# A change to a kernel

A Trainium2 kernel in raw Bass. Each change is traced through the code before it is run; then its result is given, and at the end why.

## The inputs

From the reference program:

~~~python
kernel_name = 'mk_lm_tower_d1_tok_ids512_r4_e1dd5a'
~~~

The reference program's inputs, by name, type and shape:

~~~text
x: int32 [16, 256]
L0_tok_pos_table: float32 [512, 128]
L0_tok_nest_table: float32 [16, 128]
L0_tok_seg_table: float32 [8, 128]
L0_tok_W: float32 [384, 128]
L0_attn_w_qkv: float32 [1536, 128]
L0_attn_w_out: float32 [128, 512]
L0_attn_b_out: float32 [128]
L0_attn_proj: float32 [64, 64]
L0_ffn_Wg: float32 [128, 8]
L0_ffn_bg: float32 [8]
L0_ffn_W1: float32 [8, 128, 512]
L0_ffn_b1: float32 [8, 512]
L0_ffn_W2: float32 [8, 512, 128]
L0_ffn_b2: float32 [8, 128]
~~~

## The kernel

This version passes the check below. Parts that the changes do not touch are left out, as marked.

~~~python
import struct
from contextlib import ExitStack
import concourse.bass as bass
from concourse import mybir
class Steps:
    def __init__(self, eng, sem):
        self.eng, self.sem, self.count = eng, sem, 0
    def done(self, instruction):
        self.add(instruction)
        self.wait()
    def add(self, instruction):
        instruction.then_inc(self.sem, 1)
        self.count += 1
        return self.count
    def until(self, count):
        self.eng.wait_ge(self.sem, count)
    def wait(self):
        self.eng.wait_ge(self.sem, self.count)
# ... lines 19 to 28 left out
def wait(eng, sem, count):
    if not isinstance(count, int) or count > 0:
        eng.wait_ge(sem, count)
def lm_tower_kernel(nc, x, pos_table, nest_table, seg_table, tok_w, w_qkv, w_out, b_out, proj,
# ... lines 33 to 40 left out
    AX = mybir.AxisListType
    B, S = x.shape
    P = 128
    D = tok_w.shape[1]
    SEQS = B
    TILES = B * S // P
    HEADS, DH = 8, 64
    HC = HEADS // 2
    HD = HEADS * DH
    NNEST, NSEG = nest_table.shape[0], seg_table.shape[0]
    E = w_gate.shape[1]
    E_BITS = (E - 1).bit_length()
    FF = w_one.shape[2]
    FC = FF // P
    TOP = 2
    LN_EPS, D_EPS, TOP_EPS = 1e-5, 1e-4, 0.01
    SLOT = 32
    PARTS = 3
# ... lines 59 to 62 left out
    FTILES = (CHOICES + E * (P - 1)) // P
    EMPTY = E * CAP
    EMPTIES = FTILES - CHOICES // P
    SLOTS = EMPTY + EMPTIES * P
    DX = D + E
    WEIGHT_AT, SECOND_AT, PLACE_AT = D + E, D + E + 1, D + E + 2
    ROW = PLACE_AT + E
# ... lines 70 to 73 left out
    L1 = SEQS - 2
    HEAD_SEQS = 2
    RING = 6
    GROUPS = -(-FTILES // RING)
    DIGITS = RING + 2
# ... lines 79 to 84 stand in the diff
    SUMMED = 2 * EARLY_SEQS
    SUMMED_BY = TOP * EARLY_SEQS * S // P + E
    assert EARLY < SUMMED_BY <= FTILES - 2 * RING and SUMMED_BY % 2 == 0
    JOINED = 3
    PLACED = FTILES - JOINED
    assert SUMMED_BY + 2 * RING <= PLACED
    def live(n, count=SEQS):
        return not isinstance(n, int) or 0 <= n < count
    def sequences(body):
        for p in range(-2, SEQS):
            body(p, p % 2, p // 2)
# ... lines 96 to 107 left out
    class EarlyTiles:
        def __init__(self, eng, body, groups=None, known=None):
            self.eng, self.body, self.groups, self.known = eng, body, groups, known
            self.next, self.experts = -2, None
        def load(self):
# ... lines 113 to 120 stand in the diff
            self.next = last
        def rest(self):
            self.until(EARLY)
    def slot_tiles(eng, body, groups=None, loops=SUMMED_BY // RING - EARLY // RING):
        def load(group):
            return load_experts(eng, groups, group)
# ... lines 127 to 130 left out
        for n in range(EARLY + loops * RING, FTILES + 2):
            if n % RING == 0 and n < FTILES:
                first = n
# ... lines 134 to 136 left out
    with ctx:
        def sb(name, shape, dt=f32):
# ... lines 139 to 143 left out
        ident = sb("ident", [P, P])
        before = sb("before", [P, P], bf16)
# ... lines 146 to 161 left out
        expert_at = sb("expert_at", [P, E + 1])
        token_id = sb("token_id", [P, TILES])
        tile_id = sb("tile_id", [P, FTILES])
# ... lines 165 to 181 left out
        b1_rows = sb("b1_rows", [E * FC, P])
        b1_T = sb("b1_T", [P, E * FC])
# ... lines 184 to 209 left out
        stats = sb("stats", [P, 2, 6])
# ... lines 211 to 223 left out
        stats2 = sb("stats2", [P, 2, 6])
# ... lines 225 to 234 left out
        next_row = sb("next_row", [P, E])
        row_at = sb("row_at", [P, 2, E])
        row_id = sb("row_id", [P, 3, 2, TOP], i32)
        tiles_to = sb("tiles_to", [P, E])
        shift_at = sb("shift_at", [P, 2 * E + 1])
        shift_by = sb("shift_by", [P, 2 * E])
        no_tiles = sb("no_tiles", [P, 2 * E])
        past = sb("past", [P, LISTED, 2 * E])
        past_by = sb("past_by", [P, LISTED, 2 * E])
        rows_of = sb("rows_of", [P, 2, E])
        rows_of_up = sb("rows_of_up", [P, 2, E], i32)
        tiles_by = sb("tiles_by", [P, 2, E], i32)
# ... lines 247 to 249 left out
        shared = sb("shared", [P, E])
# ... lines 251 to 253 left out
        expert_f = sb("expert_f", [P, LISTED])
        second_list = sb("second_list", [P, LATER])
        first_f = sb("first_f", [P, LISTED])
        tile_expert = sb("tile_expert", [P, GROUPS * RING + RING])
# ... lines 258 to 260 left out
        group_experts = sb("group_experts", [P, GROUPS], i32)
        tile_row = sb("tile_row", [P, FTILES], i32)
        pad_at = sb("pad_at", [P, E], i32)
        spent = qkv_rows[:, :, :].rearrange("p a c -> p (a c)")
        slot_rows = spent[:, 0:RING * ROW].rearrange("p (a r) -> p a r", a=RING)
# ... lines 266 to 288 left out
        ps_q = pb("ps_q", [P, HD])
        ps_k = pb("ps_k", [P, HD])
        ps_v = pb("ps_v", [P, HD])
        ps_qT = pb("ps_qT", [P, HD])
        ps_out = pb("ps_out", [P, 2, HD])
        ps_oy = pb("ps_oy", [P, HD])
# ... lines 295 to 302 stand in the diff
        ids_dram = nc.dram_tensor("ids_dram", [2, 2, B, P], bf16)
        slots_dram = nc.dram_tensor("slots_dram", [SLOTS, ROW], f32)
# ... lines 305 to 314 left out
        s_ffn_w = sem("ffn_weights_in")
# ... lines 316 to 318 left out
        s_vec = sem("vector_chain")
# ... lines 320 to 322 left out
        s_row_head, s_row = sem("first_rows_in"), sem("rows_in")
# ... lines 324 to 336 left out
        s_row_gap = sem("row_gaps_made")
        s_ones = sem("v_ones_made")
        s_hot = sem("one_hot_ready")
        s_emb = sem("embedding_done")
        s_st = sem("embedding_statistics_done")
        s_mom, s_norm, s_shift = sem("moments_ready"), sem("norm_scales_ready"), sem("second_shifts_ready")
        s_change = sem("one_hot_change_ready")
        s_q, s_k, s_v = sem("q_done"), sem("k_done"), sem("v_done")
        s_qs, s_ks = sem("q_shifted"), sem("k_shifted")
        s_kp, s_vo = sem("k_prime_ready"), sem("v_ready")
        s_c, s_cr = sem("context_done"), sem("context_ready")
        s_qT, s_qTr = sem("qT_done"), sem("qT_ready")
        s_o, s_or = sem("out_done"), sem("heads_out_ready")
        s_oT, s_oTr = sem("oT_done"), sem("oT_ready")
        s_y, s_h2 = sem("y_done"), sem("h2_ready")
        s_mom2 = sem("moments2_ready")
# ... lines 353 to 359 left out
        s_slots = [sem(f"rows_in_slots{a}") for a in range(2)]
        s_late = [sem(f"late_rows_in_slots{a}") for a in range(2)]
        s_b1_w = sem("b1_rows_in")
        s_w1, s_w2 = sem("w1_of_tile_ready"), sem("w2_of_tile_ready")
        s_b1, s_b1r = sem("b1_transposed"), sem("b1_ready")
        s_empty = sem("empty_rows_in_slots")
        s_tiles = sem("slot_tiles_known")
        s_groups = sem("group_experts_known")
        s_pad_at = sem("padding_places_known")
        s_pad = sem("padding_in_slots")
        s_slot = [sem(f"slot_rows_in{a}") for a in range(RING)]
# ... lines 371 to 387 left out
        EMB_DMAS, ATT_DMAS, FFN_DMAS, GATE_DMAS = 7, 4, E + 2, 3
# ... lines 389 to 421 left out
        def write_last(eng, c):
# ... lines 423 to 430 stand in the diff
            eng.dma_start(nest_rows[SLOT * r:SLOT * r + NNEST, :], nest_table[:, :]).then_inc(s_emb_w, 16)
            eng.dma_start(seg_rows[SLOT * r + NNEST:SLOT * r + NNEST + NSEG, :], seg_table[:, :]).then_inc(s_emb_w, 16)
        @block.sync
        def _(sp):
# ... lines 435 to 459 left out
            sp.dma_start(w1_all[:, :].rearrange("p (e f) -> p e f", e=E), w_one.rearrange("e d f -> d e f"))\
                .then_inc(s_ffn_w, 16)
            sp.dma_start(w2_all[:, :, FC * D:], b_two.rearrange("(o e) d -> o e d", o=1).to_broadcast([P, E, D]))\
                .then_inc(s_ffn_w, 16)
            for e in range(E):
                sp.dma_start(w2_all[:, e, 0:FC * D].rearrange("p (c d) -> p c d", c=FC),
                             w_two[e, :, :].rearrange("(c p) d -> p c d", p=P)).then_inc(s_ffn_w, 16)
            sp.wait_ge(s_pads, 1)
# ... lines 468 to 481 stand in the diff
                elif isinstance(n, int) and 0 <= n < PLACED:
# ... lines 483 to 488 left out
            early.load()
            for e in range(E):
# ... lines 491 to 497 stand in the diff
                sp.wait_ge(s_late[a], 16 * 2 * TOP * (SEQS - EARLY_SEQS) // 2)
# ... lines 499 to 506 left out
        def _(pool):
# ... lines 508 to 516 left out
            nc.gpsimd.memset(ln_eps[:, :], LN_EPS)
# ... lines 518 to 523 stand in the diff
                                    base=0, pattern=[[-1, P]], channel_multiplier=1).then_inc(s_ident, 1)
            for j in range(2):
                at = j * (HALF * S + P)
                nc.gpsimd.memset(row_of[:, at:at + P], -1.0).then_inc(s_row_gap, 1)
# ... lines 528 to 636 left out
            def place_y(n, a, i, experts):
                if not live(n, PLACED):
                    return
                if isinstance(n, int) and n == EARLY - 1:
                    pool.wait_ge(s_y_zero, 16 * TOP)
# ... lines 642 to 646 left out
            early = EarlyTiles(pool, place_y)
            early.load()
# ... lines 649 to 664 stand in the diff
        @block.scalar
        def _(act):
# ... lines 667 to 678 left out
            def table_low(n):
                act.wait_ge(s_tab_two, n + 1)
                nc.scalar.activation(qkv_table[0:SLOT, n, :], rest_two[:, n, :], ACT.Copy).then_inc(s_tab_out, 1)
# ... lines 682 to 710 left out
            def k_exp(t, b, a):
                act.wait_ge(s_ks, t + 1)
                nc.scalar.activation(k_prime[:, a, :], k_prime[:, a, :], ACT.Exp, scale=rstd[:, b, a:a + 1])\
                    .then_inc(s_kp, 1)
# ... lines 715 to 720 left out
            def qT_exp(t, a):
                act.wait_ge(s_qT, t + 1)
                wait(act, s_o, t - 1)
                nc.scalar.activation(qT[:, a, :, :], ps_qT[:, :], ACT.Exp).then_inc(s_qTr, 1)
            def context_copy(t, a):
                act.wait_ge(s_c, t + 1)
                nc.scalar.activation(context[0:DH, a, :, 0, :], ps_ctx[0:DH], ACT.Copy)
                nc.scalar.activation(context[DH:P, a, :, 1, :], ps_ctx[DH:P], ACT.Copy).then_inc(s_cr, 1)
            def oT_copy(t, a):
                act.wait_ge(s_oT, t + 1)
                nc.scalar.activation(oT[:, a, :, :], ps_oy[:, :], ACT.Copy).then_inc(s_oTr, 1)
            def y_copy(t):
                act.wait_ge(s_y, t + 1)
                nc.scalar.activation(h[:, t, :], ps_oy[:, 0:DX], ACT.Copy).then_inc(s_h2, 1)
# ... lines 735 to 740 left out
            def exps_of(p, a):
# ... lines 742 to 747 left out
            def row_places(p, a):
                act.wait_ge(s_mask, p + 1)
                for k in range(2):
# ... lines 751 to 787 stand in the diff
                    nc.scalar.activation(sT[:, (a + 1) % 2, :], ps_slot[:, 0:P], ACT.Copy).then_inc(s_sTr, 1)
# ... lines 789 to 795 left out
                if live(n - 2, FTILES):
                    b = (a - 2) % RING
                    act.wait_ge(s_yb, n - 1)
                    if live(n - 2 - RING, FTILES):
# ... lines 800 to 820 stand in the diff
            slot_tiles(act, slot_tile, groups=group_experts)
# ... lines 822 to 824 left out
        def _(dve):
# ... lines 826 to 856 left out
            def last_rest_of_qkv(n):
                dve.wait_ge(s_tab_mid, n + 1)
                nc.vector.tensor_tensor(rest_two[:, n, :], rest_one[0:SLOT, n, :], qkv_table[0:SLOT, n, :], ALU.subtract)\
                    .then_inc(s_tab_two, 1)
# ... lines 861 to 874 left out
            def hot(p):
                wait(dve, s_y, 2 * (p - HOTS) + 2)
                at = p * S if p < HALF else p * S + P
                nc.vector.tensor_scalar(one_hot[:, p % HOTS, :], row_of[:, at:at + P + S], table_id[:, 0:1], None,
                                        ALU.is_equal).then_inc(s_hot, 1)
            def embedding_stats(t):
                dve.wait_ge(s_emb, t + 1)
                nc.vector.bn_stats(stats[:, t % 2, :], ps_ln[:, 0:D]).then_inc(s_st, 1)
            def second_stats(p):
                dve.wait_ge(s_h2, 2 * p + 2)
                for j in range(2):
                    last = nc.vector.bn_stats(stats2[:, j, :], h[:, 2 * p + j, 0:D])
                return step.add(last)
            def moments_of(a, st, first, out_sem):
                for j in range(2):
                    last = nc.vector.bn_aggr(moments[:, a, first + j, :], st[:, j, :])
                last.then_inc(out_sem, 1)
            def head_max(t, ps, n, done_sem):
                dve.wait_ge(done_sem, t + 1)
                return step.add(nc.vector.tensor_reduce(qk_max[:, n, :], ps[:, :].rearrange("p (h f) -> p h f", h=HEADS),
                                                 AX.X, ALU.max))
# ... lines 896 to 901 left out
            def scale_q_max(t, a):
                dve.wait_ge(s_norm, t // 2 + 1)
                return step.add(nc.vector.tensor_scalar(q_max[:, :], qk_max[:, 0, :], rstd[:, t // 2 % 2, a:a + 1], None,
                                                        ALU.mult))
# ... lines 906 to 912 left out
            def invert(t):
                dve.wait_ge(s_o, t + 1)
                return step.add(nc.vector.reciprocal(d_inv[:, :].rearrange("p (r c) -> p r c", r=2), heads[:, :, :, DH]))
            def divide(t, a):
                nc.vector.tensor_tensor(
                    heads_out[:, a, :].rearrange("p (r c d) -> p r c d", r=2, c=HC), heads[:, :, :, 0:DH],
                    d_inv[:, :].rearrange("p (r c) -> p r c", r=2)[:, :, :, None].to_broadcast([P, 2, HC, DH]),
                    ALU.mult).then_inc(s_or, 1)
            def find_top(p):
                dve.wait_ge(s_lg, p + 1)
                for j in range(2):
                    last = nc.vector.max(top[:, j, :], logits[:, p % 2, j, :])
                return step.add(last)
            def find_top_ids(p):
                for j in range(2):
                    last = nc.vector.max_index(top_id[:, j, :], top[:, j, :], logits[:, p % 2, j, :])
                return step.add(last)
            def below_top(p):
                wait(dve, s_exps, p)
                nc.vector.tensor_tensor(below_second[:, :], top[:, :, 1], top[:, :, 0], ALU.subtract)
                nc.vector.tensor_tensor(below[:, :, :], logits[:, p % 2, :, :], top[:, :, 0:1].to_broadcast([P, 2, E]),
                                        ALU.subtract).then_inc(s_below, 1)
            def choose(p):
                wait(dve, s_row_at, p)
                return step.add(nc.vector.tensor_tensor(
                    chosen[:, :, :, :], expert_id[:, None, None, :].to_broadcast([P, 2, TOP, E]),
                    top_id[:, :, 0:TOP, None].to_broadcast([P, 2, TOP, E]), ALU.is_equal))
            def mark():
                nc.vector.tensor_tensor(mask[:, :, :], chosen[:, :, 0, :], chosen[:, :, 1, :], ALU.add)\
# ... lines 942 to 1040 stand in the diff
            def gates(p):
# ... lines 1042 to 1050 left out
            def shifts_of(to, starts, count):
                step.done(nc.vector.scalar_tensor_tensor(shift_at[:, 1:count + 1], to, -float(P), starts[:, 1:count + 1],
# ... lines 1053 to 1067 stand in the diff
                                                  digit[:, None, :].to_broadcast([P, count, RING]), ALU.mult))
                step.done(nc.vector.tensor_reduce(group_f[:, 0:count], digits[:, 0:count, :], AX.X, ALU.add))
                step.done(nc.vector.scalar_tensor_tensor(group_f[:, 0:count], by_group[:, first + 1:last + 1, 0],
                                                         float(E ** RING), group_f[:, 0:count], ALU.mult, ALU.add))
# ... lines 1072 to 1103 stand in the diff
                step.add(nc.vector.scalar_tensor_tensor(later_at[:, E:2 * E], shared[:, :], float(P), expert_at[:, 0:E],
# ... lines 1105 to 1144 left out
            def later_rows():
                step.wait()
                nc.vector.tensor_tensor(tile_row[:, EARLY:FTILES], first_f[:, 0:LATER], later_row[:, :], ALU.add)\
                    .then_inc(s_tiles, 1)
            def later_experts():
# ... lines 1150 to 1152 left out
                step.add(nc.vector.tensor_scalar(tile_expert[:, EARLY:FTILES], expert_f[:, 0:LATER], float(E - 1), None,
# ... lines 1154 to 1181 stand in the diff
                    wait(dve, s_down, n - 1)
# ... lines 1183 to 1212 left out
            def spread_out(n, expert):
                i, to = n - PLACED, joined_to[:, n - PLACED:n - PLACED + 1]
# ... lines 1215 to 1218 left out
                nc.vector.tensor_scalar(spread[i], token_at[:, :, :], to, None, ALU.is_equal).then_inc(s_spread, 1)
            def add_y(c, k):
                if k == 0:
                    dve.wait_ge(s_read[c], 16 * TOP)
                else:
                    dve.wait_ge(s_first, c + 1)
# ... lines 1225 to 1275 stand in the diff
            for k in range(TOP):
# ... lines 1277 to 1292 left out
        def _(pe):
# ... lines 1294 to 1429 left out
            def y_product(t, a):
# ... lines 1431 to 1434 left out
                for c in range(HC):
                    last = nc.tensor.matmul(ps_oy[:, 0:DX], oT[:, a, c, :], out_w[:, c, :], start=False, stop=(c == HC - 1))
# ... lines 1437 to 1445 stand in the diff
                nc.tensor.matmul(ranks[:, 2 * E:3 * E], ones[:, :], mask[:, 0, :], start=True, stop=False)
                nc.tensor.matmul(ranks[:, 2 * E:3 * E], ones[:, :], mask[:, 1, :], start=False, stop=True)\
                    .then_inc(s_rank, 1)
            def sequence(p, a, half):
                for j in range(2):
# ... lines 1451 to 1469 left out
                    if live(t + 1, TILES):
# ... lines 1471 to 1482 stand in the diff
                if live(n, FTILES):
                    pe.wait_ge(s_sTr, n + 1)
                    pe.wait_ge(s_w1, n + 1)
                    for half in range(2):
                        wait(pe, s_hid[half], n - 1)
# ... lines 1488 to 1502 left out
            def join(i):
# ... lines 1504 to 1506 left out
                for t in range(TILES - SUMMED):
                    last = nc.tensor.matmul(ps_joined[t // Y_TILES][:, t % Y_TILES * D:t % Y_TILES * D + D], spread[i][:, t, :],
                                            y[:, n % RING, :], start=(i == 0 and t % Y_TILES == 0),
# ... lines 1510 to 1529 stand in the diff
            for i in range(JOINED):
# ... lines 1531 to 1550 left out
~~~

## The check

Each version is built for the chip and then run in the instruction-level simulator with its race detector on. The run must end, and the outputs must be finite and agree with the reference within bounds. A version can fail by a data race, a semaphore race, a deadlock, NaN or inf, wrong values, a read of memory that it has not written, or a refusal by the build. The simulator fills memory that was never written with NaN and refuses most reads of bytes that still belong to an earlier tile. The race detector takes semaphore waits and drains, with what follows from them, as order. Queue order serves between TensorE's matmuls and transposes, except in the row-tile case below; on another engine it does not order a compute instruction's write after an earlier compute instruction's read, whatever the distance. It also counts as data races, when nothing orders them, two engines on one PSUM bank and 32-partition quadrant, reads included; two matmuls from different row tiles of one tiling mode into one bank and quadrant; and two Pool instructions in which different Q7 cores both read or both write the same 16 partitions, the cores being counted from each operand's start partition. A wait on an engine's compute instruction covers its earlier compute instructions. Most reads of SBUF or PSUM bytes last written under another tensor's name are refused, padding included.

## Change 1, to the kernel above

~~~diff
--- before.py
+++ after.py
@@ -79,6 +79,7 @@
     assert DIGITS * E_BITS <= 24
     EARLY_SEQS = L1 - 2
     EARLY = 6 * RING
+    FIRST = 2 * RING
     LATER = FTILES - EARLY
     LISTED = max(EARLY, LATER)
     assert TOP * EARLY_SEQS * S // P - E + 1 >= EARLY
@@ -113,8 +114,8 @@
             self.experts = load_experts(self.eng, self.groups, 0)
         def until(self, last):
             for n in range(self.next, last):
-                if n == EARLY - 2 and self.known is not None:
-                    self.eng.wait_ge(self.known, 2)
+                if n in (FIRST, EARLY - 2) and self.known is not None:
+                    self.eng.wait_ge(self.known, 2 if n == FIRST else 3)
                 if n == EARLY - 2 or (n > 0 and n % RING == 0):
                     self.experts = load_experts(self.eng, self.groups, max(n, 0) // RING)
                 self.body(n, n % RING, n // RING, self.experts(n - max(n, 0) // RING * RING))
@@ -295,8 +296,9 @@
         ps_ln = pb("ps_ln", [P, HD])
         ps_ctx = ps_qT[:, 0:HC * (DH + 1)].rearrange("p (c d) -> p c d", c=HC)
         heads = ps_out[:, :, 0:HC * (DH + 1)].rearrange("p r (c d) -> p r c d", c=HC)
-        ps_slot, ps_y = ps_qT, (ps_oy, ps_v)
+        ps_slot, ps_y = ps_ln, (ps_v, ps_oy)
         ps_b1 = ps_q[:, 0:E * FC]
+        ranks_at = ps_qT[:, HD - 3 * E:HD]
         BLOCKS = (range(FC - 1), range(FC - 1, FC))
         ps_joined = (ps_q, ps_k)
         ps_up = ((ps_q[:, :], ps_k[:, :]), (ps_out[:, 0, :], ps_out[:, 1, :]))
@@ -423,8 +425,6 @@
             eng.wait_ge(s_tot, c + 1)
             first = SUMMED + c * Y_TILES
             write(eng, first, first + Y_TILES, y_last[:, 0, c * Y_TILES:c * Y_TILES + Y_TILES, :])
-        def ranks_in(p):
-            return ps_ln[:, 0:3 * E] if p >= SEQS - 3 else ps_qT[:, HD - 3 * E:HD]
         def place_of(p, a):
             return 2 if p == SEQS - 1 else a
         def load_tables(eng, r):
@@ -468,14 +468,16 @@
             sp.dma_start(slots_dram[EMPTY:SLOTS, :].rearrange("(n p) r -> p n r", p=P), empty_rows[:, :, :])\
                 .then_inc(s_empty, 16)
             zero_last(sp)
-            sp.wait_ge(s_tiles, 1)
-            firsts = [sp.value_load(tile_row[0:1, n:n + 1], min_val=0, max_val=SLOTS - P) for n in range(RING)]
             for a in range(2):
                 sp.wait_ge(s_slots[a], 16 * 2 * TOP * EARLY_SEQS // 2)
+            sp.wait_ge(s_tiles, 1)
             for n in range(RING):
-                sp.dma_start(slot_rows[:, n, :], slots_dram[bass.ds(firsts[n], P), :]).then_inc(s_slot[n], 16)
+                at = sp.value_load(tile_row[0:1, n:n + 1], min_val=0, max_val=SLOTS - P)
+                sp.dma_start(slot_rows[:, n, :], slots_dram[bass.ds(at, P), :]).then_inc(s_slot[n], 16)
             def load_ahead(n, a, i, experts):
                 if live(n, FTILES) and live(n + RING, FTILES):
+                    if isinstance(n, int) and n == FIRST - RING:
+                        sp.wait_ge(s_tiles, 2)
                     sp.wait_ge(s_meta, n + 1)
                     at = sp.value_load(tile_row[0:1, span(n + RING, 1)], min_val=0, max_val=SLOTS - P)
                     sp.dma_start(slot_rows[:, a, :], slots_dram[bass.ds(at, P), :]).then_inc(s_slot[a], 16)
@@ -491,7 +493,7 @@
                 early.until(EARLY - RING - E + e)
                 pad(sp, e)
             early.until(EARLY - RING)
-            sp.wait_ge(s_tiles, 2)
+            sp.wait_ge(s_tiles, 3)
             sp.wait_ge(s_pad, 16 * E)
             sp.wait_ge(s_empty, 16)
             for a in range(2):
@@ -518,6 +520,9 @@
             nc.gpsimd.memset(zero[:, :], 0.0)
             nc.gpsimd.memset(minus_one[:, :], -1.0)
             nc.gpsimd.memset(top_eps[:, :], TOP_EPS)
+            nc.gpsimd.memset(tile_expert[:, :], 0.0)
+            nc.gpsimd.memset(shift_at[:, :], 0.0)
+            nc.gpsimd.memset(no_tiles[:, :], 0.0)
             nc.gpsimd.memset(one[:, :], 1.0)
             step.done(nc.gpsimd.memset(centre[:, :], -1.0 / D))
             nc.gpsimd.affine_select(out=centre[:, :], in_=centre[:, :], compare_op=ALU.not_equal, fill=1.0 - 1.0 / D,
@@ -649,16 +654,17 @@
             q = SEQS - 3
             weigh(q, q % 2)
             scatter(q, q % 2)
+            early.until(3)
             scale(SEQS, 0)
-            early.until(9)
+            early.until(12)
             weigh(SEQS - 2, 0)
             for n in range(2 * TOP):
-                early.until(9 + n)
+                early.until(13 + 2 * n)
                 scatter(SEQS - 2, 0, first=n, last=n + 1)
-            early.until(17)
+            early.until(20)
             weigh(SEQS - 1, 1)
             for n in range(2 * TOP):
-                early.until(17 + 2 * n)
+                early.until(21 + 2 * n)
                 scatter(SEQS - 1, 1, first=n, last=n + 1)
             early.rest()
             slot_tiles(pool, place_y)
@@ -751,37 +757,6 @@
                     last = nc.scalar.activation(rows[:, place_of(p, a), k, PLACE_AT:ROW], chosen[:, k, 1, :], ACT.Identity,
                                                 bias=token_id[:, 2 * p + k:2 * p + k + 1], scale=float(B * S))
                 last.then_inc(s_row_at, 1)
-            def sequence(p, a, half):
-                for j in range(2):
-                    t = 2 * p + j
-                    if live(p):
-                        context_copy(t, j)
-                    if j == 0 and live(p - 3):
-                        exps_of(p - 3, 1 - a)
-                    if p == -1 and j == 0:
-                        table_low(2)
-                    if live(t - 1, TILES):
-                        oT_copy(t - 1, 1 - j)
-                    if j == 1 and live(p - 2):
-                        wait(act, s_slots[a], 16 * 2 * TOP * (half - 1))
-                        normalize_second(p - 2, a)
-                    if live(t + 1, TILES):
-                        k_exp(t + 1, (p + j) % 2, 1 - j)
-                    if j == 0 and live(p - 3):
-                        row_places(p - 3, 1 - a)
-                    if live(t + 1, TILES):
-                        qT_exp(t + 1, 1 - j)
-                    if live(t + 2, TILES):
-                        v_copy(t + 2, p + 1, 1 - a, j)
-                    if live(t - 1, TILES):
-                        y_copy(t - 1)
-            act.wait_ge(s_ones, 3)
-            sequences(sequence)
-            exps_of(SEQS - 3, 1)
-            row_places(SEQS - 3, 1)
-            act.wait_ge(s_b1, 1)
-            nc.scalar.activation(b1_T[:, :], ps_b1, ACT.Copy).then_inc(s_b1r, 1)
-            act.wait_ge(s_b1r, 1)
             def slot_tile(n, a, i, experts):
                 if live(n + 1, FTILES):
                     act.wait_ge(s_sT, n + 2)
@@ -800,21 +775,55 @@
                         act.wait_ge(s_placed[b], 16 * (i if b == a - 2 else i - 1))
                     nc.scalar.activation(y[:, b, :], y_biased[:, b % 2, :], ACT.Copy,
                                          scale=slot_w[:, b, :]).then_inc(s_yr, 1)
-            act.wait_ge(s_groups, 1)
             early = EarlyTiles(act, slot_tile, group_experts, s_groups)
-            early.load()
+            def sequence(p, a, half):
+                for j in range(2):
+                    t = 2 * p + j
+                    if live(p):
+                        context_copy(t, j)
+                    if j == 0 and live(p - 3):
+                        exps_of(p - 3, 1 - a)
+                    if p == -1 and j == 0:
+                        table_low(2)
+                    if live(t - 1, TILES):
+                        oT_copy(t - 1, 1 - j)
+                    if t == TILES - 1:
+                        early.until(0)
+                    if j == 1 and live(p - 2):
+                        wait(act, s_slots[a], 16 * 2 * TOP * (half - 1))
+                        normalize_second(p - 2, a)
+                    if live(t + 1, TILES):
+                        k_exp(t + 1, (p + j) % 2, 1 - j)
+                    if j == 0 and live(p - 3):
+                        row_places(p - 3, 1 - a)
+                    if live(t + 1, TILES):
+                        qT_exp(t + 1, 1 - j)
+                    if live(t + 2, TILES):
+                        v_copy(t + 2, p + 1, 1 - a, j)
+                    if live(t - 1, TILES):
+                        y_copy(t - 1)
+                    if t == TILES - 2:
+                        act.wait_ge(s_b1, 1)
+                        nc.scalar.activation(b1_T[:, :], ps_b1, ACT.Copy).then_inc(s_b1r, 1)
+                        act.wait_ge(s_groups, 1)
+                        early.load()
+            act.wait_ge(s_ones, 3)
+            sequences(sequence)
+            early.until(1)
             oT_copy(TILES - 1, 1)
-            early.until(1)
+            early.until(2)
+            exps_of(SEQS - 3, 1)
+            row_places(SEQS - 3, 1)
             y_copy(TILES - 1)
-            early.until(2)
+            early.until(3)
             act.wait_ge(s_late[0], 16 * 2 * TOP)
             normalize_second(SEQS - 2, 0)
-            early.until(7)
+            early.until(9)
+            normalize_second(SEQS - 1, 1)
+            early.until(10)
             exps_of(SEQS - 2, 0)
             row_places(SEQS - 2, 0)
-            early.until(8)
-            normalize_second(SEQS - 1, 1)
-            early.until(14)
+            early.until(16)
             exps_of(SEQS - 1, 1)
             row_places(SEQS - 1, 1)
             early.rest()
@@ -942,99 +951,20 @@
                     .then_inc(s_mask, 1)
             def read_ranks(p):
                 dve.wait_ge(s_rank, p + 1)
-                return step.add(nc.vector.tensor_tensor(row_at[:, :, :], ranks_in(p)[:, 0:2 * E].rearrange("p (j e) -> p j e", j=2),
+                return step.add(nc.vector.tensor_tensor(row_at[:, :, :], ranks_at[:, 0:2 * E].rearrange("p (j e) -> p j e", j=2),
                                                  next_row[:, None, :].to_broadcast([P, 2, E]), ALU.add))
-            def move_next_row(p):
-                nc.vector.tensor_tensor(next_row[:, :], ranks_in(p)[:, 2 * E:3 * E], next_row[:, :], ALU.add)\
+            def move_next_row():
+                nc.vector.tensor_tensor(next_row[:, :], ranks_at[:, 2 * E:3 * E], next_row[:, :], ALU.add)\
                     .then_inc(s_rankr, 1)
             def rows_of_choices():
                 return step.add(nc.vector.tensor_tensor(chosen_at[:, :, :, :], chosen[:, :, :, :],
                                                  row_at[:, :, None, :].to_broadcast([P, 2, TOP, E]), ALU.mult))
             def give_rows(p, a):
                 nc.vector.tensor_reduce(row_id[:, place_of(p, a), :, :], chosen_at[:, :, :, :], AX.X, ALU.max).then_inc(s_id, 1)
-            def even(p, a):
-                t = 2 * p
-                more, q_more, choice = live(t + 1, TILES), live(t + 2, TILES), live(p - 3)
-                if more:
-                    k_found = head_max(t + 1, ps_k, 1, s_k)
-                    step.until(k_found)
-                    subtract_k_max(t + 1, 1)
-                if q_more:
-                    q_found = head_max(t + 2, ps_q, 0, s_q)
-                if choice:
-                    ranked = read_ranks(p - 3)
-                if q_more:
-                    step.until(q_found)
-                    q_found = scale_q_max(t + 2, 0)
-                if choice:
-                    step.until(ranked)
-                    move_next_row(p - 3)
-                    located = rows_of_choices()
-                if live(p):
-                    inverted = invert(t)
-                if q_more:
-                    step.until(q_found)
-                    subtract_q_max(t + 2, 0)
-                if choice:
-                    step.until(located)
-                    give_rows(p - 3, 1 - a)
-                if p + 2 == HEAD_SEQS:
-                    dve.wait_ge(s_row, 2 * 16 * PARTS)
-                if live(p + 2):
-                    hot(p + 2)
-                if live(p):
-                    step.until(inverted)
-                    divide(t, 0)
-            def odd(p, a):
-                t = 2 * p + 1
-                more, q_more, choice = live(t + 1, TILES), live(t + 2, TILES), live(p - 2)
-                if more:
-                    k_found = head_max(t + 1, ps_k, 1, s_k)
-                if choice:
-                    found = find_top(p - 2)
-                if more:
-                    step.until(k_found)
-                    subtract_k_max(t + 1, 0)
-                if choice:
-                    step.until(found)
-                    below_top(p - 2)
-                    named = find_top_ids(p - 2)
-                if q_more:
-                    q_found = head_max(t + 2, ps_q, 0, s_q)
-                if choice:
-                    step.until(named)
-                    chose = choose(p - 2)
-                if live(p + 2):
-                    embedding_stats(2 * p + 4)
-                if live(p - 1):
-                    second = second_stats(p - 1)
-                if q_more:
-                    step.until(q_found)
-                    q_found = scale_q_max(t + 2, 1)
-                if choice:
-                    step.until(chose)
-                    mark()
-                if live(p):
-                    inverted = invert(t)
-                if live(p + 2):
-                    embedding_stats(2 * p + 5)
-                if q_more:
-                    step.until(q_found)
-                    subtract_q_max(t + 2, 1)
-                wait(dve, s_norm, p + 1)
-                if live(p - 1):
-                    step.until(second)
-                    moments_of(a, stats2, 2, s_mom2)
-                if live(p + 2):
-                    dve.wait_ge(s_st, 2 * p + 6)
-                    moments_of(a, stats, 0, s_mom)
-                if live(p):
-                    step.until(inverted)
-                    divide(t, 1)
             def ranks(p, a):
                 read_ranks(p)
                 step.wait()
-                move_next_row(p)
+                move_next_row()
                 rows_of_choices()
                 step.wait()
                 give_rows(p, a)
@@ -1053,15 +983,6 @@
                                                          ALU.mult, ALU.add))
                 step.done(nc.vector.tensor_tensor(shift_by[:, 0:count], shift_at[:, 1:count + 1], shift_at[:, 0:count],
                                                   ALU.subtract))
-            def experts_of(to, lists, count):
-                at = (slice(None), slice(0, count), slice(0, lists))
-                shape = [P, count, lists]
-                step.done(nc.vector.tensor_tensor(past[at], to[:, None, :].to_broadcast(shape),
-                                                  tile_id[:, 0:count, None].to_broadcast(shape), ALU.is_le))
-                step.add(nc.vector.tensor_reduce(expert_f[:, 0:count], past[at], AX.X, ALU.add))
-                step.done(nc.vector.tensor_tensor(past_by[at], past[at],
-                                                  shift_by[:, None, 0:lists].to_broadcast(shape), ALU.mult))
-                step.done(nc.vector.tensor_reduce(first_f[:, 0:count], past_by[at], AX.X, ALU.add))
             def words_of(first, last):
                 count = last - first
                 step.done(nc.vector.tensor_tensor(digits[:, 0:count, :], by_group[:, first:last, :],
@@ -1072,32 +993,59 @@
                 nc.vector.scalar_tensor_tensor(group_experts[:, first:last], by_group[:, first + 1:last + 1, 1],
                                                float(E ** (RING + 1)), group_f[:, 0:count], ALU.mult, ALU.add)\
                     .then_inc(s_groups, 1)
-            def tiles_up_to(which):
-                step.done(nc.vector.tensor_tensor(rows_of[:, 0, :], next_row[:, :], expert_at[:, 0:E], ALU.subtract))
-                for n in which:
-                    step.add(nc.vector.tensor_scalar(rows_of_up[:, n, :], rows_of[:, 0, :], float(n * (P - 1)), None, ALU.add))
-                step.wait()
-                step.done(nc.vector.tensor_scalar(tiles_by[:, which.start:which.stop, :],
-                                                  rows_of_up[:, which.start:which.stop, :], P.bit_length() - 1, None,
-                                                  ALU.logical_shift_right))
-            def early_counts():
-                step.add(nc.vector.memset(tile_expert[:, :], 0.0))
-                step.add(nc.vector.memset(shift_at[:, :], 0.0))
-                step.add(nc.vector.memset(no_tiles[:, :], 0.0))
+            def next_step(last, instruction):
+                step.until(last)
+                return step.add(instruction)
+            def rows_of_early():
                 dve.wait_ge(s_rankr, EARLY_SEQS)
-                tiles_up_to(range(0, 2))
-                step.done(nc.vector.tensor_tensor_scan(tiles_to[:, :], tiles_by[:, 0, :], no_tiles[:, 0:E], 0.0,
-                                                       ALU.add, ALU.add))
+                return step.add(nc.vector.tensor_tensor(rows_of[:, 0, :], next_row[:, :], expert_at[:, 0:E], ALU.subtract))
+            def tiles_up(last):
+                step.until(last)
+                for n in range(2):
+                    last = step.add(nc.vector.tensor_scalar(rows_of_up[:, n, :], rows_of[:, 0, :], float(n * (P - 1)), None,
+                                                            ALU.add))
+                return last
+            def tiles_counted(last):
+                step.until(last)
+                return step.add(nc.vector.tensor_scalar(tiles_by[:, :, :], rows_of_up[:, :, :], P.bit_length() - 1, None,
+                                                        ALU.logical_shift_right))
+            def tiles_summed(last):
+                step.until(last)
+                step.add(nc.vector.tensor_copy(shared[:, :], tiles_by[:, 1, :]))
+                return step.add(nc.vector.tensor_tensor_scan(tiles_to[:, :], tiles_by[:, 0, :], no_tiles[:, 0:E], 0.0,
+                                                             ALU.add, ALU.add))
+            def early_shift_at(last):
+                step.until(last)
                 step.add(nc.vector.tensor_scalar(taken_to[:, :], tiles_to[:, :], float(EARLY), None, ALU.min))
-                step.add(nc.vector.tensor_copy(shared[:, :], tiles_by[:, 1, :]))
-                shifts_of(tiles_to[:, :], expert_at, E)
-            def early_tiles():
-                experts_of(tiles_to, E, EARLY)
-                nc.vector.scalar_tensor_tensor(tile_row[:, 0:EARLY], tile_id[:, 0:EARLY], float(P), first_f[:, 0:EARLY],
-                                               ALU.mult, ALU.add).then_inc(s_tiles, 1)
-            def early_words():
-                step.done(nc.vector.tensor_scalar(tile_expert[:, 0:EARLY], expert_f[:, 0:EARLY], float(E - 1), None, ALU.min))
-                words_of(0, EARLY // RING)
+                return step.add(nc.vector.scalar_tensor_tensor(shift_at[:, 1:E + 1], tiles_to[:, :], -float(P),
+                                                               expert_at[:, 1:E + 1], ALU.mult, ALU.add))
+            def early_shift_by(last):
+                step.until(last)
+                return step.add(nc.vector.tensor_tensor(shift_by[:, 0:E], shift_at[:, 1:E + 1], shift_at[:, 0:E],
+                                                        ALU.subtract))
+            def early_past(first, count):
+                shape = [P, count, E]
+                return step.add(nc.vector.tensor_tensor(past[:, first:first + count, 0:E],
+                                                        tiles_to[:, None, :].to_broadcast(shape),
+                                                        tile_id[:, first:first + count, None].to_broadcast(shape), ALU.is_le))
+            def early_past_by(last, first, count):
+                step.until(last)
+                return step.add(nc.vector.tensor_tensor(past_by[:, first:first + count, 0:E], past[:, first:first + count, 0:E],
+                                                        shift_by[:, None, 0:E].to_broadcast([P, count, E]), ALU.mult))
+            def early_experts(first, count):
+                return step.add(nc.vector.tensor_reduce(expert_f[:, first:first + count], past[:, first:first + count, 0:E],
+                                                        AX.X, ALU.add))
+            def early_firsts(last, first, count):
+                step.until(last)
+                return step.add(nc.vector.tensor_reduce(first_f[:, first:first + count], past_by[:, first:first + count, 0:E],
+                                                        AX.X, ALU.add))
+            def early_rows(last, first, count):
+                step.until(last)
+                nc.vector.scalar_tensor_tensor(tile_row[:, first:first + count], tile_id[:, first:first + count], float(P),
+                                               first_f[:, first:first + count], ALU.mult, ALU.add).then_inc(s_tiles, 1)
+            def early_words(first, count):
+                at = slice(first * RING, first * RING + count)
+                step.done(nc.vector.tensor_scalar(tile_expert[:, at], expert_f[:, at], float(E - 1), None, ALU.min))
             def taken_by_early():
                 step.add(nc.vector.tensor_copy(taken[:, 0:1], taken_to[:, 0:1]))
                 step.add(nc.vector.tensor_copy(later_at[:, 2 * E:2 * E + 1], expert_at[:, E:E + 1]))
@@ -1154,28 +1102,8 @@
                                                  ALU.min))
             def later_words():
                 step.wait()
-                dve.wait_ge(s_groups, 1)
+                dve.wait_ge(s_groups, 2)
                 words_of(EARLY // RING - 1, GROUPS)
-            def sequence(p, a, half):
-                even(p, a)
-                if p == -1:
-                    last_rest_of_qkv(2)
-                if p == L1:
-                    early_counts()
-                if p == L1 + 1:
-                    early_words()
-                    dve.wait_ge(s_groups, 1)
-                    early.load()
-                odd(p, a)
-                if p == L1:
-                    early_tiles()
-            dve.wait_ge(s_row_gap, 2)
-            dve.wait_ge(s_row_head, 16 * PARTS)
-            early = EarlyTiles(dve, None, group_experts, s_groups)
-            sequences(sequence)
-            dve.wait_ge(s_groups, 1)
-            dve.wait_ge(s_ffn_w, 16 * FFN_DMAS)
-            dve.wait_ge(s_b1r, 1)
             def slot_tile(n, a, i, experts):
                 if live(n, FTILES):
                     dve.wait_ge(s_up[1], n + 1)
@@ -1225,51 +1153,181 @@
                 at = slice(c * Y_TILES, c * Y_TILES + Y_TILES)
                 nc.vector.tensor_tensor(h[:, at, 0:D], h[:, at, 0:D], y_sum[:, k, at, :], ALU.add)\
                     .then_inc(s_first if k == 0 else s_sum, 1)
-            early.body = slot_tile
+            def even(p, a):
+                t = 2 * p
+                more, q_more, choice = live(t + 1, TILES), live(t + 2, TILES), live(p - 3)
+                if more:
+                    k_found = head_max(t + 1, ps_k, 1, s_k)
+                    step.until(k_found)
+                    subtract_k_max(t + 1, 1)
+                if q_more:
+                    q_found = head_max(t + 2, ps_q, 0, s_q)
+                if choice:
+                    ranked = read_ranks(p - 3)
+                if q_more:
+                    step.until(q_found)
+                    q_found = scale_q_max(t + 2, 0)
+                if choice:
+                    step.until(ranked)
+                    move_next_row()
+                    located = rows_of_choices()
+                if p == L1:
+                    listed = rows_of_early()
+                if live(p):
+                    inverted = invert(t)
+                if q_more:
+                    step.until(q_found)
+                    subtract_q_max(t + 2, 0)
+                if p == L1:
+                    listed = tiles_up(listed)
+                if choice:
+                    step.until(located)
+                    give_rows(p - 3, 1 - a)
+                if p + 2 == HEAD_SEQS:
+                    dve.wait_ge(s_row, 2 * 16 * PARTS)
+                if live(p + 2):
+                    hot(p + 2)
+                if p == L1:
+                    listed = tiles_counted(listed)
+                if live(p):
+                    step.until(inverted)
+                    divide(t, 0)
+                if p == L1:
+                    tiles_summed(listed)
+            def odd(p, a):
+                t = 2 * p + 1
+                more, q_more, choice = live(t + 1, TILES), live(t + 2, TILES), live(p - 2)
+                first = step.count
+                if more:
+                    k_found = head_max(t + 1, ps_k, 1, s_k)
+                if p == L1:
+                    listed = early_shift_at(first)
+                if choice:
+                    found = find_top(p - 2)
+                if more:
+                    step.until(k_found)
+                    subtract_k_max(t + 1, 0)
+                if p == L1:
+                    listed = early_shift_by(listed)
+                    early_past(0, FIRST + 2)
+                if choice:
+                    step.until(found)
+                    below_top(p - 2)
+                    named = find_top_ids(p - 2)
+                if q_more:
+                    q_found = head_max(t + 2, ps_q, 0, s_q)
+                if p == L1:
+                    listed = early_past_by(named, 0, FIRST + 2)
+                if choice:
+                    step.until(named)
+                    chose = choose(p - 2)
+                if live(p + 2):
+                    embedding_stats(2 * p + 4)
+                if live(p - 1):
+                    second = second_stats(p - 1)
+                if q_more:
+                    step.until(q_found)
+                    q_found = scale_q_max(t + 2, 1)
+                if p == L1:
+                    listed = early_firsts(listed, 0, FIRST + 2)
+                if choice:
+                    step.until(chose)
+                    mark()
+                if live(p):
+                    inverted = invert(t)
+                if live(p + 2):
+                    embedding_stats(2 * p + 5)
+                if q_more:
+                    step.until(q_found)
+                    subtract_q_max(t + 2, 1)
+                if p == L1:
+                    early_rows(listed, 0, FIRST)
+                    early_experts(0, FIRST + 2)
+                wait(dve, s_norm, p + 1)
+                if live(p - 1):
+                    step.until(second)
+                    moments_of(a, stats2, 2, s_mom2)
+                if live(p + 2):
+                    dve.wait_ge(s_st, 2 * p + 6)
+                    moments_of(a, stats, 0, s_mom)
+                if live(p):
+                    step.until(inverted)
+                    divide(t, 1)
+            early = EarlyTiles(dve, slot_tile, group_experts, s_groups)
+            def sequence(p, a, half):
+                even(p, a)
+                if p == -1:
+                    last_rest_of_qkv(2)
+                if p == L1 + 1:
+                    early_words(0, FIRST + 2)
+                    words_of(0, FIRST // RING)
+                    dve.wait_ge(s_groups, 1)
+                    early.load()
+                    dve.wait_ge(s_ffn_w, 16 * FFN_DMAS)
+                    early.until(0)
+                odd(p, a)
+            dve.wait_ge(s_row_gap, 2)
+            dve.wait_ge(s_row_head, 16 * PARTS)
+            sequences(sequence)
+            dve.wait_ge(s_b1r, 1)
+            late, lates = FIRST, EARLY - FIRST
             early.until(2)
             ranks(SEQS - 3, 1)
             early.until(3)
+            listed = early_past(late, lates)
+            early_experts_after = listed
+            early.until(4)
+            listed = early_past_by(listed, late, lates)
+            step.until(early_experts_after)
+            early_experts(late, lates)
+            early.until(5)
+            listed = early_firsts(listed, late, lates)
+            early_rows(listed, late, lates)
+            early.until(6)
+            early_words(late // RING, lates)
+            words_of(FIRST // RING, EARLY // RING)
+            early.until(7)
             second_stats(SEQS - 1)
             step.wait()
             moments_of(0, stats2, 2, s_mom2)
-            early.until(4)
+            early.until(8)
             taken_by_early()
-            early.until(5)
             left_of_early()
-            early.until(6)
+            early.until(9)
             gates(SEQS - 2)
-            early.until(9)
+            early.until(12)
             ranks(SEQS - 2, 0)
-            early.until(11)
+            early.until(14)
             first_later_rows()
-            early.until(13)
+            early.until(15)
             gates(SEQS - 1)
-            early.until(16)
+            early.until(18)
             ranks(SEQS - 1, 1)
-            early.until(18)
+            early.until(20)
             all_rows()
-            early.until(19)
+            early.until(21)
             step.wait()
             rows_up()
-            early.until(20)
+            early.until(22)
             step.wait()
             later_counts()
-            early.until(21)
+            early.until(23)
             step.wait()
             shifts_of(later_to[:, :], later_at, 2 * E)
-            early.until(22)
+            early.until(24)
             lists_past()
-            early.until(23)
+            early.until(25)
             shifts_past()
-            early.until(24)
+            early.until(27)
             shift_sums()
-            early.until(25)
+            early.until(28)
             later_rows()
+            early.until(29)
             list_numbers()
-            early.until(26)
+            early.until(30)
             step.wait()
             later_experts()
-            early.until(27)
+            early.until(32)
             later_words()
             early.rest()
             slot_tiles(dve, slot_tile, groups=group_experts)
@@ -1437,9 +1495,8 @@
                 last.then_inc(s_y, 1)
             def rank_product(p):
                 pe.wait_ge(s_mask, p + 1)
-                if p < SEQS - 3:
-                    pe.wait_ge(s_cr, 2 * (p + 3) + 1)
-                ranks = ranks_in(p)
+                pe.wait_ge(s_cr, min(2 * (p + 3) + 1, TILES))
+                ranks = ranks_at
                 nc.tensor.matmul(ranks[:, 0:E], before[:, :], mask[:, 0, :], start=True, stop=True)
                 nc.tensor.matmul(ranks[:, E:2 * E], before[:, :], mask[:, 1, :], start=True, stop=False)
                 nc.tensor.matmul(ranks[:, E:2 * E], ones[:, :], mask[:, 0, :], start=False, stop=True)
@@ -1471,12 +1528,21 @@
                         q_transpose(t + 1, 1 - j)
                     if p == -1:
                         v_product(t + 2, 1 - a, j)
+                    if t == TILES - 2:
+                        b1_transpose()
+                    if t == TILES - 1:
+                        early.until(0)
                     if live(t - 1, TILES):
                         y_product(t - 1, 1 - j)
-            sequences(sequence)
+            def b1_transpose():
+                pe.wait_ge(s_b1_w, 16)
+                pe.wait_ge(s_qs, TILES)
+                nc.tensor.transpose(ps_b1, b1_rows[:, :], ident[0:E * FC, 0:E * FC]).then_inc(s_b1, 1)
             def slot_tile(n, a, i, experts):
                 if live(n + 1, FTILES):
                     b = (a + 1) % RING
+                    if isinstance(n, int) and n == -1:
+                        pe.wait_ge(s_st, TILES)
                     pe.wait_ge(s_slot[b], 16 * (i + 1 if b == a + 1 else i + 2))
                     wait(pe, s_sTr, n + 1)
                     nc.tensor.transpose(ps_slot[:, 0:P], slot_rows[:, b, 0:D], idn).then_inc(s_sT, 1)
@@ -1510,20 +1576,21 @@
                                             stop=(i == JOINED - 1 and t % Y_TILES == Y_TILES - 1), skip_group_check=True)
                     if i == JOINED - 1 and t % Y_TILES == Y_TILES - 1:
                         last.then_inc(s_joined, 1)
-            pe.wait_ge(s_b1_w, 16)
-            nc.tensor.transpose(ps_b1, b1_rows[:, :], ident[0:E * FC, 0:E * FC]).then_inc(s_b1, 1)
             early = EarlyTiles(pe, slot_tile)
             early.load()
+            sequences(sequence)
+            pe.wait_ge(s_b1r, 1)
+            pe.wait_ge(s_ks, TILES)
+            early.until(1)
             o_transpose(TILES - 1, 1)
-            early.until(0)
-            pe.wait_ge(s_b1r, 1)
-            early.until(1)
+            pe.wait_ge(s_or, TILES)
+            early.until(2)
             y_product(TILES - 1, 1)
             rank_product(SEQS - 3)
             pe.wait_ge(s_h2, TILES)
-            early.until(8)
+            early.until(11)
             rank_product(SEQS - 2)
-            early.until(15)
+            early.until(17)
             rank_product(SEQS - 1)
             early.rest()
             slot_tiles(pe, slot_tile)
~~~

### Trace

1. Hunks in order.
- `FIRST = 2 * RING` = 12; EARLY stays 36.
- `EarlyTiles.until` waits `known` at n = 12 (count 2) and n = 34 (count 3).
- PSUM: `ps_slot` moves from ps_qT to ps_ln, `ps_y` becomes (ps_v, ps_oy), and the ranks of every sequence sit in the end of ps_qT.
- SP waits on s_slots before s_tiles, on s_tiles 2 at n = 6, and on 3 before the late rows.
- Pool gains memsets of tile_expert, shift_at and no_tiles; its scatters move.
- ACT: the b1 copy, `early.load` and n = -2, -1 move into the last sequence; the tail is reordered and its own `wait_ge(s_b1r, 1)` goes.
- DVE: the early list is spread through `even`/`odd` of p = L1 for tiles 0..13; tiles 12..35 are listed in the tail; tail places move.
- PE: b1_transpose and n = -2, -1 move into the last sequence; new waits on s_st, s_ks, s_or; rank_product waits on s_cr for all p.

2. Early list, p = L1 = SEQS-2. In `even`, `move_next_row` has done sequence SEQS-5, so s_rankr = SEQS-4 = EARLY_SEQS, which is what `rows_of_early` waits for. `tiles_up`, `tiles_counted` and `tiles_summed` each start with `step.until(last)`. `odd` takes `first = step.count`, which includes the scan, so `early_shift_at(first)` sees tiles_to. `early_shift_by` waits for shift_at. `early_past(0, 14)` reads tiles_to, already waited for. `early_past_by(named, ...)` waits for find_top_ids, issued after both shift_by and past. `early_firsts` waits for past_by, and `early_rows` for the sums. Closed.

3. Is `early_experts(0, 14)` finished when `early_words` reads expert_f? `even(L1+1)` runs `step.until(k_found)` on a later count, which covers it. Closed there.

4. Who writes the zeros? shift_at[:, 0], no_tiles and tile_expert[36..] now come from Pool. These memsets stand before `step.done(... centre ...)`, and the s_row_gap increments come later. DVE's sequences start behind `wait_ge(s_row_gap, 2)`. That closes both the uninitialised read and the cross-engine order.

5. Are the words complete? words_of(0, 2) reads groups 0, 1 and the first two digits of group 2, tiles 12 and 13. `early_words(0, FIRST + 2)` fills exactly 14. words_of(2, 6) reads 12..37; 12..35 come from `early_words(2, 24)`, and 36, 37 are zeros. Group 5 is reloaded at n = 34 after count 3, before digits 36 and 37 are wanted two tiles ahead.

6. Can `later_words` now overwrite group 5 under a reader? It moved from before n = 27 to before n = 32, while the loads stand at n = 30. DVE's n = 31 waits `s_up[1]` at 32; PE's up product of 31 waits s_sTr 32, which ACT signals in its call 30, after its load. DVE's own load is covered by the `step.done` waits inside words_of. Columns 2..5 written earlier are different bytes from the columns 0, 1 being read. Closed.

7. tile_row on SP. load_ahead(n) reads column n+6: n = 5 reads 11, and n = 6 reads 12 after s_tiles 2. That increment is issued by DVE after its n = 4, and DVE's n = 4 needs only tiles already loaded. Count 3 is made before DVE's n = 28, and SP asks for it after n = 29. No cycle here.

8. PSUM ps_ln. The first slot transpose is at PE's n = -1 in the last sequence. `pe.wait_ge(s_st, TILES)` covers every printed read of ps_ln, by bn_stats; the last is issued in odd(SEQS-3). Later reuse waits on s_sTr. Ranks have left ps_ln, so no DVE read meets it.

9. ps_qT. rank_product(SEQS-3) waits s_cr min(2*SEQS+1, TILES) = TILES, so the last context copy is done. The next product waits on s_mask, and `mark` for the next sequence follows `ranks`, whose reads are waited for by step. Two engines do not meet there.

10. ps_q and ps_k. b1_transpose waits s_qs TILES, reached in odd(SEQS-2). PE then waits s_b1r and s_ks TILES before n = 0. Could n = 0 write ps_out, whose heads DVE still divides? The line choosing from ps_up is left out; the waits s_hid at n-1 show reuse after two tiles. With the pair chosen by n parity, n = 0 uses ps_q/ps_k and n = 1 uses ps_out, after `pe.wait_ge(s_or, TILES)`. The printed waits fit that pairing exactly, and nothing printed contradicts it.

11. ps_y. y of tile 0 goes to ps_v, whose last copy the context product had to wait for. y of tile 1 goes to ps_oy, in n = 2, after `pe.wait_ge(s_h2, TILES)`. The old file placed the same wait before its n = 1 with ps_oy first, which agrees with y(n-1) in call n.

12. Removed ACT wait. b1_T is written and later read as bias by ACT itself; queue order is not enough. ACT's first hidden activation waits for PE's up product of tile 0, and PE passed `pe.wait_ge(s_b1r, 1)` before it. The transitive order closes it; n = -1 touches only sT.

13. Deadlock within the last sequence. ACT waits s_groups 1 at t = TILES-2 after y_copy. DVE reaches words_of after even(SEQS-1), which needs s_k, s_o of TILES-2 and ranks of SEQS-4 (s_cr TILES-1); ACT's context copy has already given the last. ACT's n = -1 needs PE's transpose, which needs SP's rows (s_tiles 1 from odd(L1), scatters through SEQS-5). PE's b1 wait was met earlier. odd(SEQS-1) needs exps and places of SEQS-4, issued by ACT in j = 0. It closes.

14. Deadlock in the tail. ACT n = 0 needs PE n = 0, which comes before o_transpose; DVE finishes divide(TILES-1) before its n = 0. PE's h2 wait needs ACT's y_copy after n = 1, and PE's n = 1 precedes it. Pool's scale follows y of 2 (about ACT call 4), and ACT needs it only after call 8; DVE gives its moments after n = 6. gates(SEQS-2) after DVE 8, exps after ACT 9, rank after PE 10, ranks after DVE 11, weigh after y of 11: each producer is earlier. For SEQS-1: 14, 15, 16, 17, 19. The last scatter follows y of 26, before tile 36 is wanted in PE's call 35.

15. `taken_by_early()` is now followed directly by `left_of_early()`. Does the latter read copies not waited for? Its body is left out. No `step.wait()` stood between them before either, while the other stages have theirs printed or open with one. Not decidable further. The views that may share bytes with the w1 and w2 tiles are also left out.

16. Weighing: no printed line gives a fault. The riskiest new access is the slot transpose into ps_ln during the last sequence, closed by `pe.wait_ge(s_st, TILES)`; next is the up product ahead of o_transpose, guarded by s_b1r and s_ks. The remaining risk lies in left-out bodies. The forecast is a pass.

Verdict before the run: it passes the check (chance of passing: 73 in 100).

### Result

The version passed the check. It also gave the right result on a Trainium2 chip.

## Why change 1 passed

A near version failed with a data race:

~~~text
RaceCondition: Single-core race (core 0)
WRITE(group_experts) without proper synchronization with prior op READ(group_experts) which is Activation_sequencer instruction #805, but this WRITE is only synchronized with Activation_sequencer instructions through #804.
Prior Instruction I-4015 : ACT TensorLoad out=[R[Activation_tmp_load_group_experts_4014]] in=[dt.int32@group_experts_set+5:[[12, 1], [1, 1]]] 
[cut]
~~~

From that version to this one:

~~~diff
--- before.py
+++ after.py
@@ -1328,5 +1328,5 @@
             step.wait()
             later_experts()
-            early.until(31)
+            early.until(32)
             later_words()
             early.rest()
~~~

`later_words` calls `words_of(EARLY // RING - 1, GROUPS)`, so it rewrites `group_experts` from column 5. ACT reads that column at n = 30 (30 // RING = 5), and reads it again at n = 34 only after `known` reaches 3. Where the call stands in these two versions, the write must follow the first read.

With `early.until(32)`, DVE has passed `dve.wait_ge(s_up[1], n + 1)` for n = 31. PE's product of tile 31 waits `s_sTr` 32, and ACT gives that in its call 30, after its load.

With `early.until(31)`, DVE has only passed n = 30. That reaches back to `s_sTr` 31, given in ACT's call 29, before the load. The message shows this: a WRITE(group_experts) against an ACT TensorLoad of `group_experts_set+5`, instruction #805, with order only through #804. The versions differ in that one call, so one more tile supplies the missing order.

The rule comes from the message and the check's text: here the write after ACT's load needs a chain of waits that starts at that load or at a later instruction of ACT. In the kernel before change 1 the call stood before n = 27. The write there likely preceded the n = 30 load, through `act.wait_ge(s_yb, n - 1)`; the line that increments `s_yb` is left out.

The trace in hindsight. The forecast was right. Step 6 decided it: it followed `s_up[1]` at 32 to `s_sTr` 32 and to ACT's call 30, the very order that the near version lacks. Step 16 nevertheless named the `ps_ln` transpose as riskiest and left `later_words` out; no run shows that transpose failing. Step 15 goes beyond the print where it says that the other stages have their waits printed or open with one: the bodies of `lists_past`, `shifts_past` and `shift_sums` are left out, and no `step.wait()` is printed before their calls. Step 10 rested on a guess about the parity of `ps_up`, step 11 on left-out lines for which y goes to which bank, step 12 on ACT's unprinted hidden activation, and step 15 left `left_of_early` and the shared views open. The pass settles for the simulator that these doubts hide no fault which the check reports; the chip run shows a right result.

To carry over. When a block that rewrites a shared table is moved along a tile pipeline, find the other engine's read of the same column and count whether the last wait before the write reaches an instruction issued after that read; one tile too few leaves it unordered.
